# A change to a kernel

A Trainium2 kernel in raw Bass. Each change is traced through the code before it is run; then its result is given, and at the end why.

## The inputs

The reference program's inputs, by name, type and shape:

~~~text
x: float32 [16, 256, 512]
ctx_2048: float32 [16, 256, 512]
g_xattn: float32 [1]
g_ffn: float32 [1]
L0_xattn_time_decay: float32 [512]
L0_xattn_time_first: float32 [512]
L0_ffn_W1: float32 [2048, 512]
L0_ffn_W2: float32 [512, 2048]
L0_ffn_W3: float32 [2048, 512]
~~~

## The kernel

This version passes the check below. Parts that the changes do not touch are left out, as marked.

~~~python
from contextlib import ExitStack
import numpy as np
import concourse.bass as bass
from concourse import mybir
F32 = mybir.dt.float32
F16 = mybir.dt.float16
BF16 = mybir.dt.bfloat16
I32 = mybir.dt.int32
ALU = mybir.AluOpType
ACT = mybir.ActivationFunctionType
P = 128
B, T, D, H = 16, 256, 512, 2048
TOK = 512
NB = TOK // T
CHUNKS = B * T // TOK
RUNS = CHUNKS + 1
KT = D // P
SLOTS = H // P
LAG = 2
HBUF = 4
EPS = 1e-5
F16_MAX = 65504.0
RSQRT_MAGIC = float(0x5F3759DF)
NEWTON = 3
LN_STEPS = 2 + 3 * NEWTON
WP = 4
PW = H // WP
FLYS = (3, 2, 2, 3)
STAT_STEP = [(0, 1), (2, 0), (11, 1), (13, 0)]
FRONT1_END = 11
SPLIT_SLOT = {1: 6, 2: 7, 4: 8, 6: 9, 8: 10, 10: 11}
LO_ON_VECTOR = (2, 3, 4, 5, 7, 9, 11)
def flamingo_block(nc, x_in, v_in, tdf_in, gx_in, gf_in, w1_in, w3_in, w2_in, had_in, out):
    with ExitStack() as ctx:
        def sb(name, shape, dt):
            return ctx.enter_context(nc.sbuf_tensor(name, shape, dt))
        def ps(name, shape):
            return ctx.enter_context(nc.psum_tensor(name, shape, F32))
        def sem(name):
            return ctx.enter_context(nc.semaphore(name))
# ... lines 41 to 47 left out
        ea = sb("ea", [P, KT, TOK], F32)
        eb = sb("eb", [P, KT, TOK], F32)
# ... lines 50 to 65 left out
        had = sb("hadamard", [P, 2, P], F32)
        ones = sb("ones", [P, P], F32)
        cc = sb("cc", [P, 6, KT], F32)
        td, tf, exp_td, decay, bias_a, bias_b = (cc[:, i, :] for i in range(6))
        gt = sb("gt", [P, 4], F32)
        def last_pieces(w):
            return w[:, WP // 2:, :, :].rearrange("p a k n -> p (a k n)").bitcast(F32)
        raw = [x1[:, 1, :, :].rearrange("p k n -> p (k n)"), xn[:, 1, :],
               work[:, 0:4 * TOK], work[:, 4 * TOK:8 * TOK]]
        fw = [(last_pieces(w3h), last_pieces(w3l)), (last_pieces(w1h), last_pieces(w1l))]
        po = ps("po", [P, KT, TOK])
        pg = ps("pg", [P, TOK])
        pl = ps("pl", [P, TOK])
        pst = ps("pst", [P, 2, TOK])
# ... lines 80 to 83 left out
        out_stored = [sem("out_stored0"), sem("out_stored1")]
        ones_set, biases = sem("ones_set"), sem("biases")
        cst_exp, cst_tanh, cst_decay = sem("cst_exp"), sem("cst_tanh"), sem("cst_decay")
        had_mm = sem("had_mm")
        had_read = sem("had_read")
        fly_add, fly_sub = sem("fly_add"), sem("fly_sub")
        raw_hi, raw_clamped = sem("raw_hi"), sem("raw_clamped")
        raw_lo_vector, raw_lo_pool = sem("raw_lo_vector"), sem("raw_lo_pool")
        pair_sum, chan_sum = sem("pair_sum"), sem("chan_sum")
        stat = sem("stat")
        centred, squared, normed = sem("centred"), sem("squared"), sem("normed")
        newton = sem("newton")
        exp_a, exp_b = sem("exp_a"), sem("exp_b")
        weighed = sem("weighed")
        scan_b, scan_a = sem("scan_b"), sem("scan_a")
# ... lines 99 to 105 left out
        down_tail, tail_stored = sem("down_tail"), sem("tail_stored")
        def wait(eng, s, count):
            if not isinstance(count, int) or count > 0:
                eng.wait_ge(s, count)
        class Run:
            def __init__(self, r, par=0, turn=0):
                self.r, self.par, self.turn = r, par, turn
                self.half = isinstance(r, int) and r < 2
                self.cols = slice(r * T, r * T + T) if self.half else slice(0, TOK)
                self.n = T if self.half else TOK
                self.batches = (r,) if self.half else range(NB)
            def previous(self):
                return Run(0) if self.half else Run(self.r - 1, 1 - self.par)
            def tile(self, j):
                return self.r * SLOTS + (j + 1)
            def downs(self, j):
                if self.half and self.r == 0:
                    return j + 1
                return self.r * SLOTS + (j + 1 - LAG)
            def nth(self, k, of):
                return self.r * of + (k + 1)
        def run_loop(eng, body, last=RUNS - 1):
            with eng.Fori(0, (last - 2) // 2) as i:
                for k in range(2):
                    body(Run(i * 2 + (2 + k), 1 - k, i))
        def front_steps(run, j):
            if not run.half:
                ahead = Run(run.r + 1, 1 - run.par, run.turn)
                return [(ahead, j)]
            at, start, end = run.r * SLOTS + j, FRONT1_END + 1, 2 * SLOTS - 1
            return ([(Run(1), e) for e in range(SLOTS) if e * FRONT1_END // (SLOTS - 1) == at] +
                    [(Run(2, 1), e) for e in range(SLOTS)
                     if start + e * (end - start) // (SLOTS - 1) == at])
        pieces = [("w1", 0), ("w3", 0)] + [("w2", q) for q in range(KT)]
        pieces += [(w, p) for p in range(1, WP) for w in ("w1", "w3")]
        W2_0, LATE = 2, 2 + KT
        place = [2, 3] + [0, 1] * (len(pieces) // 2 - 1)
        loads = [place[:n + 1].count(place[n]) for n in range(len(pieces))]
        parts = {"w1": (w1h, w1l), "w3": (w3h, w3l), "w2": (w2h, w2l)}
        def wait_split(eng, n):
            on_vector = sum(m < n for m in LO_ON_VECTOR)
            wait(eng, raw_lo_vector, on_vector)
            wait(eng, raw_lo_pool, n - on_vector)
        def hi_of(n):
            return parts[pieces[n][0]][0][:, pieces[n][1], :, :].rearrange("p a b -> p (a b)")
        def lo_of(n):
            return parts[pieces[n][0]][1][:, pieces[n][1], :, :].rearrange("p a b -> p (a b)")
        def split_source(n):
            q = n - W2_0
            return fw[q % 2][FLYS[q] % 2] if pieces[n][0] == "w2" else raw[place[n]]
        def weights_lo(eng, n, done):
            eng.wait_ge(raw_clamped, n + 1)
            eng.tensor_tensor(lo_of(n), split_source(n), hi_of(n), ALU.subtract).then_inc(done, 1)
        def butterfly(eng, q, stage, op, half, done):
            if stage == 0:
                eng.wait_ge(had_read, KT * q + KT)
                if q >= 2:
                    wait_split(eng, W2_0 + q - 1)
            else:
                eng.wait_ge(fly_add, sum(FLYS[:q]) + stage)
                eng.wait_ge(fly_sub, sum(FLYS[:q]) + stage)
            src, dst = (fw[q % 2][(stage + i) % 2] for i in range(2))
            inner = P << (FLYS[q] - 1 - stage)
            a = src.rearrange("p (o h i) -> p o h i", h=2, i=inner)
            b = dst.rearrange("p (o h i) -> p o h i", h=2, i=inner)
            eng.tensor_tensor(b[:, :, half, :], a[:, :, 0, :], a[:, :, 1, :], op).then_inc(done, 1)
        block = ctx.enter_context(nc.Block())
        @block.sync
        def _(sp):
            raw_in = {"w1": w1_in, "w3": w3_in, "w2": w2_in}
            def load_weights(n):
                if W2_0 + 2 <= n < LATE + 2:
                    sp.wait_ge(had_mm, KT * (n - W2_0 - 1))
                elif n >= LATE + 2:
                    wait_split(sp, n - 1)
                w, p = pieces[n]
                sp.dma_start(raw[place[n]], raw_in[w][p]).then_inc(raw_loaded[place[n]], 16)
            def load_half(dst, src, half, loaded):
                cols = slice(half * T, half * T + T)
                sp.dma_start(dst[:, :, cols], src[0][:, :, cols]).then_inc(loaded[half], 16)
            def load(c):
                sp.wait_ge(x1_done, c * KT + KT)
                sp.dma_start(xin[:, :, :], x_in[c]).then_inc(x_loaded, 16)
                sp.wait_ge(num_done, c * KT + KT)
                sp.dma_start(v[:, :, :], v_in[c]).then_inc(v_loaded, 16)
            def store(c, par):
                sp.wait_ge(final, c * KT + KT)
                sp.dma_start(out[c], x1[:, par, :, :]).then_inc(out_stored[par], 16)
            def steady(run):
                store(run.r - 2, 1 - run.par)
                load(run.r + 1)
# ... lines 197 to 218 left out
            for d in range(KT):
                sp.wait_ge(final, CHUNKS * KT - KT + d + 1)
                sp.dma_start(out[CHUNKS - 1][:, d, :], x1[:, 1, d, :]).then_inc(tail_stored, 16)
            sp.wait_ge(out_stored[0], 16 * (CHUNKS // 2))
            sp.wait_ge(out_stored[1], 16 * (CHUNKS // 2 - 1))
            sp.wait_ge(tail_stored, 16 * KT)
        @block.tensor
        def _(pe):
            def statistic(run, k):
                bank = pst[:, k % 2, run.cols]
                if run.half:
                    if k == 0:
                        pe.wait_ge(x_half[run.r], 16)
                    elif k == 2:
                        pe.wait_ge(x1_done, run.nth(KT - 1, KT))
                    else:
                        pe.wait_ge(squared, run.nth(k // 2, 2))
                    src = (xin, eb, x1[:, 0, :, :], eb)[k][:, :, run.cols]
                    for t in range(KT):
                        mm = pe.matmul(bank, ones[:, :], src[:, t, :], start=(t == 0),
                                       stop=(t == KT - 1))
                    mm.then_inc(stat, 1)
                else:
                    pe.wait_ge(chan_sum, run.nth(k, 4) - 8)
                    if k % 2 == 0:
                        pe.wait_ge(centred, run.nth(k // 2, 2) - 1)
                    pe.matmul(bank, ones[:, :], psum2[:, 0, :], start=True, stop=True).then_inc(stat, 1)
            def hadamard(q, g):
                bits = KT - 1 if FLYS[q] == 2 else KT // 2
                n = W2_0 + q
                pe.wait_ge(raw_loaded[place[n]], 16 * loads[n])
                if True:
                    wait(pe, had_read, KT * (q - 1) + g + 1)
                    sources = [s for s in range(KT) if (s ^ g) & ~bits == 0]
                    for s in sources:
                        negated = bin(g & s & bits).count("1") % 2
                        mm = pe.matmul(po[:, g, :], had[:, negated, :],
                                       raw[place[n]][:, s * TOK:(s + 1) * TOK],
                                       start=(s == sources[0]), stop=(s == sources[-1]))
                    mm.then_inc(had_mm, 1)
            def up(run, j, wh, wl, bank, freed, done):
                wait(pe, freed, run.tile(j - 1))
                piece, col = j // (PW // P), j % (PW // P) * P
                for k in range(KT):
                    hi, lo = wh[:, piece, k, col:col + P], wl[:, piece, k, col:col + P]
                    nh, nl = xnh[run.par][:, k, run.cols], xnl[run.par][:, k, run.cols]
                    pe.matmul(bank[:, 0:run.n], hi, nh, start=(k == 0), stop=False)
                    pe.matmul(bank[:, 0:run.n], hi, nl, start=False, stop=False)
                    mm = pe.matmul(bank[:, 0:run.n], lo, nh, start=False, stop=(k == KT - 1))
                mm.then_inc(done, 1)
            def down_tile(run, j, d):
                b, first = j % HBUF, j == 0 and not (run.half and run.r == 1)
                acc, h, l = po[:, d, run.cols], hh[:, b, run.cols], hl[:, b, run.cols]
                pe.matmul(acc, w2h[:, d, j, :], h, start=first, stop=False, skip_group_check=True)
                pe.matmul(acc, w2h[:, d, j, :], l, start=False, stop=False, skip_group_check=True)
                return pe.matmul(acc, w2l[:, d, j, :], h, start=False, stop=(j == SLOTS - 1),
                                 skip_group_check=True)
            def down_product(run, j):
                pe.wait_ge(hid_hi, run.tile(j))
                pe.wait_ge(hid_lo, run.tile(j))
                for d in range(KT):
                    if j == 0 and not run.half:
                        pe.wait_ge(final, run.nth(d, KT) - 2 * KT)
                    mm = down_tile(run, j, d)
                mm.then_inc(down, 1)
            def ffn(run, front=True):
                pe.wait_ge(xn_hi, run.nth(0, 1))
                pe.wait_ge(xn_lo, run.nth(0, 1))
                for j in range(SLOTS):
                    steps = front_steps(run, j) if front else []
                    if run.half and run.r == 0:
                        if j % (PW // P) == 0:
                            wait_split(pe, LATE + 2 * (j * P // PW) if j else W2_0)
                        if j == LAG:
                            wait_split(pe, LATE)
                    up(run, j, w1h, w1l, pg, gated, gate)
                    for ahead, step in steps:
                        if (step, 0) in STAT_STEP:
                            statistic(ahead, STAT_STEP.index((step, 0)))
                    up(run, j, w3h, w3l, pl, hidden, lin)
                    for ahead, step in steps:
                        if (step, 1) in STAT_STEP:
                            statistic(ahead, STAT_STEP.index((step, 1)))
                    if j >= LAG:
                        down_product(run, j - LAG)
                    elif not run.half:
                        down_product(run.previous(), SLOTS - LAG + j)
            pe.wait_ge(ones_set, 1)
            statistic(Run(0), 0)
            statistic(Run(0), 1)
            pe.wait_ge(had_loaded, 16)
            for q in range(2):
                for g in range(KT):
                    hadamard(q, g)
# ... lines 313 to 325 left out
            for d in range(KT):
                for j in range(SLOTS - LAG, SLOTS):
                    pe.wait_ge(hid_hi, last.tile(j))
                    pe.wait_ge(hid_lo, last.tile(j))
                    mm = down_tile(last, j, d)
                mm.then_inc(down_tail, 1)
        @block.scalar
        def _(act):
            def squares(run, k):
                act.wait_ge(centred, run.nth(k, 2))
                act.activation(eb[:, :, run.cols], xc[:, :, run.cols], ACT.Square).then_inc(squared, 1)
            def exps(run, e, bias, done):
                act.wait_ge(normed, run.nth(0, 2))
                for k in range(KT):
                    act.activation(e[:, k, run.cols], xc[:, k, run.cols], ACT.Exp,
                                   bias=bias[:, k:k + 1]).then_inc(done, 1)
            def norm_hi(run):
                act.wait_ge(normed, run.nth(1, 2))
                if not run.half:
                    act.wait_ge(lin, run.tile(-1) - SLOTS)
                act.copy(xnh[run.par][:, :, run.cols], xc[:, :, run.cols]).then_inc(xn_hi, 1)
            def tanh(run, j):
                act.wait_ge(gate, run.tile(j))
                wait(act, gated, run.tile(j - 2))
                act.activation(th[:, j % 2, 0:run.n], pg[:, 0:run.n], ACT.Tanh,
                               scale=0.5).then_inc(tanhed, 1)
            def weights_hi(n):
                if pieces[n][0] == "w2":
                    flown = sum(FLYS[:n - W2_0 + 1])
                    act.wait_ge(fly_add, flown)
                    act.wait_ge(fly_sub, flown)
                else:
                    act.wait_ge(raw_loaded[place[n]], 16 * loads[n])
                if n == LATE + 2:
                    wait_split(act, LATE)
                act.copy(hi_of(n), split_source(n)).then_inc(raw_hi, 1)
            def read_hadamard(q):
                if q >= 2:
                    act.wait_ge(fly_add, sum(FLYS[:q - 1]))
                    act.wait_ge(fly_sub, sum(FLYS[:q - 1]))
                    if FLYS[q - 2] % 2 == 0:
                        wait_split(act, W2_0 + q - 1)
                for g in range(KT):
                    act.wait_ge(had_mm, KT * q + g + 1)
                    act.mul(fw[q % 2][0][:, g * TOK:(g + 1) * TOK], po[:, g, :],
                            float(0.5 / np.sqrt(H))).then_inc(had_read, 1)
            def front_step(run, step):
                if step == 0:
                    squares(run, 0)
                elif step == 3:
                    exps(run, ea, bias_a, exp_a)
                    exps(run, eb, bias_b, exp_b)
                elif step == 11:
                    squares(run, 1)
                elif step == 14:
                    norm_hi(run)
            def ffn(run, front=True):
                for j in range(SLOTS):
                    tanh(run, j)
                    if run.half and run.r == 0:
                        if j == 0:
                            weights_hi(LATE - 1)
                        if j in SPLIT_SLOT:
                            weights_hi(SPLIT_SLOT[j])
                    for ahead, step in front_steps(run, j) if front else []:
                        front_step(ahead, step)
            act.wait_ge(const_loaded, 48)
            act.activation(exp_td, td, ACT.Exp).then_inc(cst_exp, 1)
            act.activation(gt[:, 2:4], gt[:, 0:2], ACT.Tanh).then_inc(cst_tanh, 1)
            act.wait_ge(cst_exp, 1)
            act.activation(decay, exp_td, ACT.Exp, scale=-1.0).then_inc(cst_decay, 1)
            act.wait_ge(biases, 2)
# ... lines 398 to 416 left out
        def _(dve):
            def centre(run, k):
                dve.wait_ge(stat, run.nth(2 * k, 4))
                if k == 0:
                    wait(dve, xn_hi, run.r)
                    wait(dve, xn_lo, run.r)
                else:
                    dve.wait_ge(x1_done, run.nth(KT - 1, KT))
                src = (xin if k == 0 else x1[:, run.par, :, :])[:, :, run.cols]
                mean = pst[:, 0:1, run.cols].to_broadcast([P, KT, run.n])
                dve.tensor_tensor(xc[:, :, run.cols], src, mean, ALU.subtract).then_inc(centred, 1)
            def rsqrt(run, k):
                base = run.r * (2 * LN_STEPS)
                at = k * LN_STEPS
                ve, rs, nt = (buf[:, 0:run.n] for buf in (var_eps, rstd, newton_tmp))
                dve.wait_ge(stat, run.nth(2 * k + 1, 4))
                dve.tensor_scalar(ve, pst[:, 1, run.cols], EPS, None, ALU.add).then_inc(newton, 1)
                dve.wait_ge(newton, base + (at + 1))
                dve.tensor_scalar(rs.bitcast(I32), ve.bitcast(I32), -0.5, RSQRT_MAGIC,
                                  ALU.mult, ALU.add).then_inc(newton, 1)
                for s in range(NEWTON):
                    step = at + 2 + 3 * s
                    dve.wait_ge(newton, base + step)
                    dve.tensor_tensor(nt, rs, rs, ALU.mult).then_inc(newton, 1)
                    dve.wait_ge(newton, base + (step + 1))
                    dve.scalar_tensor_tensor(out=nt, in0=nt, scalar=-0.5, in1=ve,
                                             op0=ALU.mult, op1=ALU.mult).then_inc(newton, 1)
                    dve.wait_ge(newton, base + (step + 2))
                    dve.scalar_tensor_tensor(out=rs, in0=nt, scalar=1.5, in1=rs,
                                             op0=ALU.add, op1=ALU.mult).then_inc(newton, 1)
            def normalise(run, k):
                dve.wait_ge(newton, run.nth(k, 2) * LN_STEPS)
                dve.wait_ge(squared, run.nth(k, 2))
                scale = rstd[:, 0:run.n].unsqueeze(1).to_broadcast([P, KT, run.n])
                dve.tensor_tensor(xc[:, :, run.cols], xc[:, :, run.cols], scale,
                                  ALU.mult).then_inc(normed, 1)
            def weigh(run):
                if run.half:
                    dve.wait_ge(v_half[run.r], 16)
                else:
                    dve.wait_ge(v_loaded, run.r * 16 - 16)
                cols = run.cols
                dve.wait_ge(exp_b, run.nth(KT - 1, KT))
                dve.tensor_tensor(bv[:, :, cols], eb[:, :, cols], v[:, :, cols],
                                  ALU.mult).then_inc(weighed, 1)
                dve.wait_ge(exp_a, run.nth(KT - 1, KT))
                dve.tensor_tensor(v[:, :, cols], ea[:, :, cols], v[:, :, cols],
                                  ALU.mult).then_inc(weighed, 1)
            def scan(run, buf, done):
                dve.wait_ge(weighed, run.nth(1, 2))
                for k in range(KT):
                    for b in run.batches:
                        seq = buf[:, k, b * T:(b + 1) * T]
                        last = dve.tensor_tensor_scan(seq, decay[:, k:k + 1].to_broadcast([P, T]), seq,
                                                      0.0, ALU.mult, ALU.add)
                    last.then_inc(done, 1)
            def reciprocal(run, k):
                dve.wait_ge(den_done, run.nth(k, KT))
                dve.reciprocal(eb[:, k, run.cols], eb[:, k, run.cols]).then_inc(rec_done, 1)
            def residual(run, k):
                dve.wait_ge(y_done, run.nth(k, KT))
                if k == 0 and not run.half:
                    wait_split(dve, len(pieces))
                dve.scalar_tensor_tensor(out=x1[:, run.par, k, run.cols], in0=bv[:, k, run.cols],
                                         scalar=gt[:, 2:3], in1=xin[:, k, run.cols], op0=ALU.mult,
                                         op1=ALU.add).then_inc(x1_done, 1)
            def norm_lo(run):
                dve.wait_ge(xn_hi, run.nth(0, 1))
                dve.tensor_tensor(xnl[run.par][:, :, run.cols], xc[:, :, run.cols],
                                  xnh[run.par][:, :, run.cols], ALU.subtract).then_inc(xn_lo, 1)
            def gate_times(run, j):
                wait(dve, hidden, run.tile(j - 1))
                dve.wait_ge(tanhed, run.tile(j))
                dve.scalar_tensor_tensor(out=ug[:, 0:run.n], in0=th[:, j % 2, 0:run.n], scalar=1.0,
                                         in1=pg[:, 0:run.n], op0=ALU.add,
                                         op1=ALU.mult).then_inc(gated, 1)
            def times_lin(run, j):
                dve.wait_ge(lin, run.tile(j))
                dve.wait_ge(gated, run.tile(j))
                wait(dve, hid_lo, run.tile(j - 2))
                dve.tensor_tensor(hf[:, j % 2, run.cols], ug[:, 0:run.n], pl[:, 0:run.n],
                                  ALU.mult).then_inc(hidden, 1)
            def hidden_hi(run, j):
                if not run.half or j >= HBUF:
                    dve.wait_ge(down, run.downs(j - HBUF))
                dve.wait_ge(hidden, run.tile(j))
                dve.tensor_scalar(hh[:, j % HBUF, run.cols], hf[:, j % 2, run.cols], F16_MAX, -F16_MAX,
                                  ALU.min, ALU.max).then_inc(hid_hi, 1)
            def finish(c, par, d, done, count):
                dve.wait_ge(done, count)
                dve.scalar_tensor_tensor(out=x1[:, par, d, :], in0=po[:, d, :], scalar=gt[:, 3:4],
                                         in1=x1[:, par, d, :], op0=ALU.mult,
                                         op1=ALU.add).then_inc(final, 1)
            def clamp(n):
                dve.wait_ge(raw_hi, n + 1)
                dve.tensor_scalar(hi_of(n), hi_of(n), F16_MAX, -F16_MAX, ALU.min,
                                  ALU.max).then_inc(raw_clamped, 1)
            def sums(q, stage):
                butterfly(dve, q, stage, ALU.add, 0, fly_add)
            def front_step_early(run, step):
                if step == 3:
                    normalise(run, 0)
                if 7 <= step <= 10:
                    reciprocal(run, step - 7)
                if step == 14:
                    normalise(run, 1)
            def front_step_late(run, step):
                if step == 0:
                    centre(run, 0)
                elif step == 2:
                    rsqrt(run, 0)
                elif step == 4:
                    weigh(run)
                elif step == 5:
                    scan(run, ea, scan_b)
                elif step == 6:
                    scan(run, v, scan_a)
                    if not isinstance(run.r, int):
                        dve.wait_ge(out_stored[run.par], run.turn * 16 + 16)
                elif 7 <= step <= 10:
                    residual(run, step - 7)
                elif step == 11:
                    centre(run, 1)
                elif step == 13:
                    rsqrt(run, 1)
                elif step == 14:
                    norm_lo(run)
            def ffn(run, front=True):
                for j in range(SLOTS):
                    steps = front_steps(run, j) if front else []
                    if j == LAG and not run.half:
                        for d in range(KT):
                            finish(run.r - 2, 1 - run.par, d, down, run.downs(-1))
                    gate_times(run, j)
                    if j > 0:
                        hidden_hi(run, j - 1)
                    elif not run.half or run.r > 0:
                        hidden_hi(run.previous(), SLOTS - 1)
                    if run.half and run.r == 0 and j in SPLIT_SLOT:
                        clamp(SPLIT_SLOT[j])
                    for ahead, step in steps[:1]:
                        front_step_early(ahead, step)
                    times_lin(run, j)
                    if run.half and run.r == 0 and j == 0:
                        for stage in range(FLYS[-1]):
                            sums(KT - 1, stage)
                        clamp(LATE - 1)
                        weights_lo(dve, LATE - 1, raw_lo_vector)
                    for ahead, step in steps[:1]:
                        front_step_late(ahead, step)
                    for ahead, step in steps[1:]:
                        front_step_early(ahead, step)
                        front_step_late(ahead, step)
                    if run.half and run.r == 0 and SPLIT_SLOT.get(j) in LO_ON_VECTOR:
                        weights_lo(dve, SPLIT_SLOT[j], raw_lo_vector)
            dve.memset(ones[:, :], 1.0 / D).then_inc(ones_set, 1)
            dve.wait_ge(const_loaded, 48)
            dve.tensor_scalar(bias_a, tf, -1.0, 0.0, ALU.mult, ALU.min).then_inc(biases, 1)
            dve.tensor_scalar(bias_b, tf, 0.0, None, ALU.min).then_inc(biases, 1)
            dve.wait_ge(cst_tanh, 1)
            dve.wait_ge(cst_decay, 1)
            a = Run(0)
            centre(a, 0)
            clamp(0)
            rsqrt(a, 0)
            normalise(a, 0)
            clamp(1)
            sums(0, 0)
            weigh(a)
            scan(a, ea, scan_b)
            scan(a, v, scan_a)
# ... lines 588 to 590 left out
            for k in range(KT):
                residual(a, k)
            sums(0, 2)
            centre(a, 1)
            sums(1, 0)
            sums(1, 1)
            rsqrt(a, 1)
            normalise(a, 1)
            clamp(2)
            norm_lo(a)
            weights_lo(dve, 2, raw_lo_vector)
            sums(2, 0)
            clamp(3)
            weights_lo(dve, 3, raw_lo_vector)
            sums(2, 1)
            clamp(4)
            weights_lo(dve, 4, raw_lo_vector)
            ffn(a)
            ffn(Run(1))
            run_loop(dve, ffn)
            last = Run(RUNS - 1, 1)
# ... lines 612 to 616 left out
        def _(pool):
            def channel_sum(run, k):
                if k == 0:
                    pool.wait_ge(x_loaded, run.r * 16 - 16)
                elif k == 2:
                    pool.wait_ge(x1_done, run.nth(KT - 1, KT))
                else:
                    pool.wait_ge(squared, run.nth(k // 2, 2))
                pool.wait_ge(stat, run.nth(k, 4) - 1)
                src = (xin[:, :, :], eb[:, :, :], x1[:, run.par, :, :], eb[:, :, :])[k]
                pool.tensor_tensor(psum2[:, :, :], src[:, 0:2, :], src[:, 2:4, :],
                                   ALU.add).then_inc(pair_sum, 1)
                pool.wait_ge(pair_sum, run.nth(k, 4) - 8)
                pool.tensor_tensor(psum2[:, 0, :], psum2[:, 0, :], psum2[:, 1, :],
                                   ALU.add).then_inc(chan_sum, 1)
            def add_state(run, k, term, state, scanned, done):
                pool.wait_ge(scanned, run.nth(k, KT))
                t = term[:, k, run.cols].rearrange("p (b t) -> p b t", t=T)
                s = state[:, k, run.cols].rearrange("p (b t) -> p b t", t=T)
                pool.tensor_tensor(t[:, :, 1:T], t[:, :, 1:T], s[:, :, 0:T - 1], ALU.add)
                pool.tensor_tensor(t[:, :, 0:1], t[:, :, 0:1], s[:, :, 0:1],
                                   ALU.add).then_inc(done, 1)
            def quotient(run, k):
                pool.wait_ge(rec_done, run.nth(k, KT))
                pool.wait_ge(num_done, run.nth(k, KT))
                pool.tensor_tensor(bv[:, k, run.cols], bv[:, k, run.cols], eb[:, k, run.cols],
                                   ALU.mult).then_inc(y_done, 1)
            def hidden_lo(run, j):
                if not run.half or j >= HBUF:
                    pool.wait_ge(down, run.downs(j - HBUF))
                pool.wait_ge(hid_hi, run.tile(j))
                pool.tensor_tensor(hl[:, j % HBUF, run.cols], hf[:, j % 2, run.cols],
                                   hh[:, j % HBUF, run.cols], ALU.subtract).then_inc(hid_lo, 1)
            def differences(q, stage):
                butterfly(pool, q, stage, ALU.subtract, 1, fly_sub)
            def front_step(run, step):
                if step == 0 and not run.half:
                    channel_sum(run, 0)
                elif step == 1 and not run.half:
                    channel_sum(run, 1)
                elif step == 6:
                    for k in range(KT):
                        add_state(run, k, eb, ea, scan_b, den_done)
                elif step == 7:
                    for k in range(KT):
                        add_state(run, k, bv, v, scan_a, num_done)
                    quotient(run, 0)
                elif 8 <= step <= 10:
                    quotient(run, step - 7)
                    if step == 10 and not run.half:
                        channel_sum(run, 2)
                elif step == 12 and not run.half:
                    channel_sum(run, 3)
            def ffn(run, front=True):
                for j in range(SLOTS):
                    if run.half and run.r == 0 and j == 0:
                        for stage in range(FLYS[-1]):
                            differences(KT - 1, stage)
                    for ahead, step in front_steps(run, j) if front else []:
                        front_step(ahead, step)
                    if run.half and run.r == 0 and j in SPLIT_SLOT and SPLIT_SLOT[j] not in LO_ON_VECTOR:
                        weights_lo(pool, SPLIT_SLOT[j], raw_lo_pool)
                    if j > 0:
                        hidden_lo(run, j - 1)
                    elif not run.half or run.r > 0:
                        hidden_lo(run.previous(), SLOTS - 1)
            a = Run(0)
            weights_lo(pool, 0, raw_lo_pool)
            weights_lo(pool, 1, raw_lo_pool)
            differences(0, 0)
            for k in range(KT):
                add_state(a, k, eb, ea, scan_b, den_done)
# ... lines 689 to 703 left out
def kernel(x, ctx_2048, g_xattn, g_ffn, L0_xattn_time_decay, L0_xattn_time_first,
# ... lines 705 to 707 left out
    def chunked(a):
        return np.ascontiguousarray(
            np.asarray(a).reshape(CHUNKS, TOK, KT, P).transpose(0, 3, 2, 1))
    def up_layout(w):
        return np.ascontiguousarray(
            np.asarray(w).reshape(WP, PW, KT, P).transpose(0, 3, 2, 1).reshape(WP, P, KT * PW))
# ... lines 714 to 716 left out
    had = np.ones((1, 1), np.float32)
    while had.shape[0] < P:
        had = np.block([[had, had], [had, -had]])
# ... lines 720 to 726 left out
    args = [nc.dram_tensor(name, a.shape, F32, kind="ExternalInput").ap() for name, a in arrays.items()]
    out = nc.dram_tensor("out_t", (CHUNKS, P, KT, TOK), F32, kind="ExternalOutput").ap()
# ... lines 729 to 732 left out
~~~

## The check

Each version is built for the chip and then run in the instruction-level simulator with its race detector on. The run must end, and the outputs must be finite and agree with the reference within bounds. A version can fail by a data race, a semaphore race, a deadlock, NaN or inf, wrong values, a read of memory that it has not written, or a refusal by the build. The simulator fills memory that was never written with NaN and refuses most reads of bytes that still belong to an earlier tile.

## Change 1, to the kernel above

~~~diff
--- before.py
+++ after.py
@@ -22,13 +22,15 @@
 F16_MAX = 65504.0
 RSQRT_MAGIC = float(0x5F3759DF)
 NEWTON = 3
+NEWTON_FIRST = 2
 LN_STEPS = 2 + 3 * NEWTON
 WP = 4
 PW = H // WP
-FLYS = (3, 2, 2, 3)
+FLYS = (3, 2, 2, 2)
 STAT_STEP = [(0, 1), (2, 0), (11, 1), (13, 0)]
-FRONT1_END = 11
-SPLIT_SLOT = {1: 6, 2: 7, 4: 8, 6: 9, 8: 10, 10: 11}
+FRONT1_AT = (0, 0, 1, 2, 4, 4, 5, 5, 6, 7, 7, 9, 9, 10, 11, 11)
+FRONT2_AT = (12, 13, 15, 16, 18, 19, 20, 22, 23, 24, 25, 27, 28, 29, 30, 31)
+SPLIT_SLOT = {1: 6, 2: 7, 3: 8, 5: 9, 6: 10, 8: 11}
 LO_ON_VECTOR = (2, 3, 4, 5, 7, 9, 11)
 def flamingo_block(nc, x_in, v_in, tdf_in, gx_in, gf_in, w1_in, w3_in, w2_in, had_in, out):
     with ExitStack() as ctx:
@@ -132,10 +134,9 @@
             if not run.half:
                 ahead = Run(run.r + 1, 1 - run.par, run.turn)
                 return [(ahead, j)]
-            at, start, end = run.r * SLOTS + j, FRONT1_END + 1, 2 * SLOTS - 1
-            return ([(Run(1), e) for e in range(SLOTS) if e * FRONT1_END // (SLOTS - 1) == at] +
-                    [(Run(2, 1), e) for e in range(SLOTS)
-                     if start + e * (end - start) // (SLOTS - 1) == at])
+            at = run.r * SLOTS + j
+            return ([(Run(1), step) for step in range(SLOTS) if FRONT1_AT[step] == at] +
+                    [(Run(2, 1), step) for step in range(SLOTS) if FRONT2_AT[step] == at])
         pieces = [("w1", 0), ("w3", 0)] + [("w2", q) for q in range(KT)]
         pieces += [(w, p) for p in range(1, WP) for w in ("w1", "w3")]
         W2_0, LATE = 2, 2 + KT
@@ -247,15 +248,14 @@
                 bits = KT - 1 if FLYS[q] == 2 else KT // 2
                 n = W2_0 + q
                 pe.wait_ge(raw_loaded[place[n]], 16 * loads[n])
-                if True:
-                    wait(pe, had_read, KT * (q - 1) + g + 1)
-                    sources = [s for s in range(KT) if (s ^ g) & ~bits == 0]
-                    for s in sources:
-                        negated = bin(g & s & bits).count("1") % 2
-                        mm = pe.matmul(po[:, g, :], had[:, negated, :],
-                                       raw[place[n]][:, s * TOK:(s + 1) * TOK],
-                                       start=(s == sources[0]), stop=(s == sources[-1]))
-                    mm.then_inc(had_mm, 1)
+                wait(pe, had_read, KT * (q - 1) + g + 1)
+                sources = [s for s in range(KT) if (s ^ g) & ~bits == 0]
+                for s in sources:
+                    negated = bin(g & s & bits).count("1") % 2
+                    mm = pe.matmul(po[:, g, :], had[:, negated, :],
+                                   raw[place[n]][:, s * TOK:(s + 1) * TOK],
+                                   start=(s == sources[0]), stop=(s == sources[-1]))
+                mm.then_inc(had_mm, 1)
             def up(run, j, wh, wl, bank, freed, done):
                 wait(pe, freed, run.tile(j - 1))
                 piece, col = j // (PW // P), j % (PW // P) * P
@@ -281,6 +281,10 @@
                         pe.wait_ge(final, run.nth(d, KT) - 2 * KT)
                     mm = down_tile(run, j, d)
                 mm.then_inc(down, 1)
+            def statistics(steps, place):
+                for ahead, step in steps:
+                    if (step, place) in STAT_STEP:
+                        statistic(ahead, STAT_STEP.index((step, place)))
             def ffn(run, front=True):
                 pe.wait_ge(xn_hi, run.nth(0, 1))
                 pe.wait_ge(xn_lo, run.nth(0, 1))
@@ -292,17 +296,18 @@
                         if j == LAG:
                             wait_split(pe, LATE)
                     up(run, j, w1h, w1l, pg, gated, gate)
-                    for ahead, step in steps:
-                        if (step, 0) in STAT_STEP:
-                            statistic(ahead, STAT_STEP.index((step, 0)))
+                    if not run.half:
+                        statistics(steps, 0)
                     up(run, j, w3h, w3l, pl, hidden, lin)
-                    for ahead, step in steps:
-                        if (step, 1) in STAT_STEP:
-                            statistic(ahead, STAT_STEP.index((step, 1)))
+                    if not run.half:
+                        statistics(steps, 1)
                     if j >= LAG:
                         down_product(run, j - LAG)
                     elif not run.half:
                         down_product(run.previous(), SLOTS - LAG + j)
+                    if run.half:
+                        statistics(steps, 0)
+                        statistics(steps, 1)
             pe.wait_ge(ones_set, 1)
             statistic(Run(0), 0)
             statistic(Run(0), 1)
@@ -372,9 +377,6 @@
             def front_step(run, step):
                 if step == 0:
                     squares(run, 0)
-                elif step == 3:
-                    exps(run, ea, bias_a, exp_a)
-                    exps(run, eb, bias_b, exp_b)
                 elif step == 11:
                     squares(run, 1)
                 elif step == 14:
@@ -382,13 +384,22 @@
             def ffn(run, front=True):
                 for j in range(SLOTS):
                     tanh(run, j)
+                    for ahead, step in front_steps(run, j) if front else []:
+                        front_step(ahead, step)
+                        if step == 3 and not run.half:
+                            exps(ahead, eb, bias_b, exp_b)
+                            exps(ahead, ea, bias_a, exp_a)
+                        elif step == 4 and run.half:
+                            exps(ahead, ea, bias_a, exp_a)
+                    if run.half and j > 0:
+                        for ahead, step in front_steps(run, j - 1):
+                            if step == 3:
+                                exps(ahead, eb, bias_b, exp_b)
                     if run.half and run.r == 0:
                         if j == 0:
                             weights_hi(LATE - 1)
                         if j in SPLIT_SLOT:
                             weights_hi(SPLIT_SLOT[j])
-                    for ahead, step in front_steps(run, j) if front else []:
-                        front_step(ahead, step)
             act.wait_ge(const_loaded, 48)
             act.activation(exp_td, td, ACT.Exp).then_inc(cst_exp, 1)
             act.activation(gt[:, 2:4], gt[:, 0:2], ACT.Tanh).then_inc(cst_tanh, 1)
@@ -425,16 +436,17 @@
                 src = (xin if k == 0 else x1[:, run.par, :, :])[:, :, run.cols]
                 mean = pst[:, 0:1, run.cols].to_broadcast([P, KT, run.n])
                 dve.tensor_tensor(xc[:, :, run.cols], src, mean, ALU.subtract).then_inc(centred, 1)
-            def rsqrt(run, k):
+            def rsqrt(run, k, steps):
                 base = run.r * (2 * LN_STEPS)
                 at = k * LN_STEPS
                 ve, rs, nt = (buf[:, 0:run.n] for buf in (var_eps, rstd, newton_tmp))
-                dve.wait_ge(stat, run.nth(2 * k + 1, 4))
-                dve.tensor_scalar(ve, pst[:, 1, run.cols], EPS, None, ALU.add).then_inc(newton, 1)
-                dve.wait_ge(newton, base + (at + 1))
-                dve.tensor_scalar(rs.bitcast(I32), ve.bitcast(I32), -0.5, RSQRT_MAGIC,
-                                  ALU.mult, ALU.add).then_inc(newton, 1)
-                for s in range(NEWTON):
+                if 0 in steps:
+                    dve.wait_ge(stat, run.nth(2 * k + 1, 4))
+                    dve.tensor_scalar(ve, pst[:, 1, run.cols], EPS, None, ALU.add).then_inc(newton, 1)
+                    dve.wait_ge(newton, base + (at + 1))
+                    dve.tensor_scalar(rs.bitcast(I32), ve.bitcast(I32), -0.5, RSQRT_MAGIC,
+                                      ALU.mult, ALU.add).then_inc(newton, 1)
+                for s in steps:
                     step = at + 2 + 3 * s
                     dve.wait_ge(newton, base + step)
                     dve.tensor_tensor(nt, rs, rs, ALU.mult).then_inc(newton, 1)
@@ -513,34 +525,38 @@
                                   ALU.max).then_inc(raw_clamped, 1)
             def sums(q, stage):
                 butterfly(dve, q, stage, ALU.add, 0, fly_add)
-            def front_step_early(run, step):
-                if step == 3:
-                    normalise(run, 0)
-                if 7 <= step <= 10:
-                    reciprocal(run, step - 7)
-                if step == 14:
-                    normalise(run, 1)
-            def front_step_late(run, step):
-                if step == 0:
-                    centre(run, 0)
-                elif step == 2:
-                    rsqrt(run, 0)
-                elif step == 4:
-                    weigh(run)
-                elif step == 5:
-                    scan(run, ea, scan_b)
-                elif step == 6:
-                    scan(run, v, scan_a)
-                    if not isinstance(run.r, int):
-                        dve.wait_ge(out_stored[run.par], run.turn * 16 + 16)
-                elif 7 <= step <= 10:
-                    residual(run, step - 7)
-                elif step == 11:
-                    centre(run, 1)
-                elif step == 13:
-                    rsqrt(run, 1)
-                elif step == 14:
-                    norm_lo(run)
+            def front_step(run, step, early, late, first_newton):
+                if early:
+                    if step == 3:
+                        rsqrt(run, 0, range(first_newton, NEWTON))
+                        normalise(run, 0)
+                    elif 7 <= step <= 10:
+                        reciprocal(run, step - 7)
+                    elif step == 14:
+                        rsqrt(run, 1, range(first_newton, NEWTON))
+                        normalise(run, 1)
+                if late:
+                    if step == 0:
+                        centre(run, 0)
+                    elif step == 2:
+                        rsqrt(run, 0, range(first_newton))
+                    elif step == 4:
+                        weigh(run)
+                    elif step == 5:
+                        scan(run, ea, scan_b)
+                    elif step == 6:
+                        scan(run, v, scan_a)
+                        if not isinstance(run.r, int):
+                            dve.wait_ge(out_stored[run.par], run.turn * 16 + 16)
+                    elif 9 <= step <= 10:
+                        residual(run, 2 * step - 18)
+                        residual(run, 2 * step - 17)
+                    elif step == 11:
+                        centre(run, 1)
+                    elif step == 13:
+                        rsqrt(run, 1, range(first_newton))
+                    elif step == 14:
+                        norm_lo(run)
             def ffn(run, front=True):
                 for j in range(SLOTS):
                     steps = front_steps(run, j) if front else []
@@ -552,23 +568,24 @@
                         hidden_hi(run, j - 1)
                     elif not run.half or run.r > 0:
                         hidden_hi(run.previous(), SLOTS - 1)
-                    if run.half and run.r == 0 and j in SPLIT_SLOT:
-                        clamp(SPLIT_SLOT[j])
-                    for ahead, step in steps[:1]:
-                        front_step_early(ahead, step)
+                    if not run.half:
+                        for ahead, step in steps:
+                            front_step(ahead, step, True, False, NEWTON)
                     times_lin(run, j)
+                    for ahead, step in steps:
+                        if run.half:
+                            front_step(ahead, step, True, True, NEWTON_FIRST)
+                        else:
+                            front_step(ahead, step, False, True, NEWTON)
                     if run.half and run.r == 0 and j == 0:
                         for stage in range(FLYS[-1]):
                             sums(KT - 1, stage)
                         clamp(LATE - 1)
                         weights_lo(dve, LATE - 1, raw_lo_vector)
-                    for ahead, step in steps[:1]:
-                        front_step_late(ahead, step)
-                    for ahead, step in steps[1:]:
-                        front_step_early(ahead, step)
-                        front_step_late(ahead, step)
-                    if run.half and run.r == 0 and SPLIT_SLOT.get(j) in LO_ON_VECTOR:
-                        weights_lo(dve, SPLIT_SLOT[j], raw_lo_vector)
+                    if run.half and run.r == 0 and j in SPLIT_SLOT:
+                        clamp(SPLIT_SLOT[j])
+                        if SPLIT_SLOT[j] in LO_ON_VECTOR:
+                            weights_lo(dve, SPLIT_SLOT[j], raw_lo_vector)
             dve.memset(ones[:, :], 1.0 / D).then_inc(ones_set, 1)
             dve.wait_ge(const_loaded, 48)
             dve.tensor_scalar(bias_a, tf, -1.0, 0.0, ALU.mult, ALU.min).then_inc(biases, 1)
@@ -578,7 +595,7 @@
             a = Run(0)
             centre(a, 0)
             clamp(0)
-            rsqrt(a, 0)
+            rsqrt(a, 0, range(NEWTON))
             normalise(a, 0)
             clamp(1)
             sums(0, 0)
@@ -594,15 +611,18 @@
             centre(a, 1)
             sums(1, 0)
             sums(1, 1)
-            rsqrt(a, 1)
+            rsqrt(a, 1, range(NEWTON))
             normalise(a, 1)
             clamp(2)
             norm_lo(a)
+            for stage in range(2, FLYS[1]):
+                sums(1, stage)
             weights_lo(dve, 2, raw_lo_vector)
             sums(2, 0)
             clamp(3)
             weights_lo(dve, 3, raw_lo_vector)
-            sums(2, 1)
+            for stage in range(1, FLYS[2]):
+                sums(2, stage)
             clamp(4)
             weights_lo(dve, 4, raw_lo_vector)
             ffn(a)
@@ -650,9 +670,7 @@
             def differences(q, stage):
                 butterfly(pool, q, stage, ALU.subtract, 1, fly_sub)
             def front_step(run, step):
-                if step == 0 and not run.half:
-                    channel_sum(run, 0)
-                elif step == 1 and not run.half:
+                if step == 1 and not run.half:
                     channel_sum(run, 1)
                 elif step == 6:
                     for k in range(KT):
@@ -667,19 +685,31 @@
                         channel_sum(run, 2)
                 elif step == 12 and not run.half:
                     channel_sum(run, 3)
+            def last_lo(run, j):
+                if j > 0:
+                    hidden_lo(run, j - 1)
+                elif not run.half or run.r > 0:
+                    hidden_lo(run.previous(), SLOTS - 1)
             def ffn(run, front=True):
                 for j in range(SLOTS):
-                    if run.half and run.r == 0 and j == 0:
-                        for stage in range(FLYS[-1]):
-                            differences(KT - 1, stage)
-                    for ahead, step in front_steps(run, j) if front else []:
-                        front_step(ahead, step)
-                    if run.half and run.r == 0 and j in SPLIT_SLOT and SPLIT_SLOT[j] not in LO_ON_VECTOR:
-                        weights_lo(pool, SPLIT_SLOT[j], raw_lo_pool)
-                    if j > 0:
-                        hidden_lo(run, j - 1)
-                    elif not run.half or run.r > 0:
-                        hidden_lo(run.previous(), SLOTS - 1)
+                    if run.half:
+                        last_lo(run, j)
+                        if run.r == 0 and j == 0:
+                            for stage in range(FLYS[-1]):
+                                differences(KT - 1, stage)
+                        for ahead, step in front_steps(run, j):
+                            front_step(ahead, step)
+                        for ahead, step in front_steps(run, j + 1):
+                            if step == 0 and not ahead.half:
+                                channel_sum(ahead, 0)
+                        if run.r == 0 and j in SPLIT_SLOT and SPLIT_SLOT[j] not in LO_ON_VECTOR:
+                            weights_lo(pool, SPLIT_SLOT[j], raw_lo_pool)
+                    else:
+                        for ahead, step in front_steps(run, j) if front else []:
+                            if step == 0:
+                                channel_sum(ahead, 0)
+                            front_step(ahead, step)
+                        last_lo(run, j)
             a = Run(0)
             weights_lo(pool, 0, raw_lo_pool)
             weights_lo(pool, 1, raw_lo_pool)
~~~

### Trace

1. The hunks in diff order.
- Constants: `NEWTON_FIRST = 2`, `FLYS[3]` from 3 to 2, tables `FRONT1_AT` and `FRONT2_AT`, and `SPLIT_SLOT` moved earlier.
- `front_steps`: table lookup.
- `hadamard`: `if True` removed.
- Tensor `ffn`: in half runs the statistics move to the slot's end (`pst`, `stat`).
- Scalar: the exponentials are split (`ea`, `eb`), and weight copies come after the front steps.
- Vector: `rsqrt` takes a step range; residuals are paired at steps 9 and 10; in half runs all front work follows `times_lin`; the clamp moves late.
- Vector start: loops over `FLYS[1]` and `FLYS[2]`.
- Pool: in half runs `hidden_lo` comes first, and `channel_sum(0)` runs one slot early (`psum2`).

2. `FLYS[3] = 2` gives `bits = 3` for q=3, so each `po[:, g, :]` sums four sources. The signs come from `bin(g & s & bits)`, as at q=1 and q=2. That covers both block bits. The butterflies use inner 256 then 128, which covers the two bits inside 512. Together with the 128-wide matrix that is 2048 = 128·4·4, so the transform is complete.

3. Does the split read the right buffer? Stage 0 goes `fw[1][0]` to `fw[1][1]`, and stage 1 goes back. `fw[q % 2][FLYS[q] % 2]` is now `fw[1][0]`, the last destination. Stage 1 overwrites `fw[1][0]` only after `fly_add` and `fly_sub` reach 7+1=8, when both stage-0 reads are complete. `weights_hi(5)` waits for 9, and both engines loop `range(FLYS[-1])`, reaching 9.

4. `fw[1]` lies over w1 pieces 2 and 3, first rewritten by n=8, now at slot 3 instead of 4. `weights_hi(8)` has `if n == LATE + 2: wait_split(act, LATE)`, so splits 0 to 5 are done. The lo write follows the clamp, which follows that copy. n=9 over `fw[0]` comes later on the same engine.

5. Weight deadlines in run 0. The tensor engine waits at j=4 for n<8 (slots 1, 2), at j=8 for n<10 (slots 3, 5), and at j=12 for n<12 (slots 6, 8). Each split ends before the slot that needs it. From n=8 on, the load for n waits for split n-2: n=11 needs n=9 at slot 5, and n=10 needs n=8 at slot 3. The sync engine's issue order of these loads is left out; a load placed behind `load(1)` would matter, but nothing printed shows that.

6. Slot 0 of run 0 carries Run(1) steps 0 and 1. Tensor: both `up` calls, then statistic 0 takes `stat` to 5. Vector: after `times_lin(0)`, `centre` waits for 5 and takes `centred` to 3. Scalar: `tanh(0)`, then squares waits for 3, then `weights_hi(5)`. Pool runs its two differences without waiting for any of that. Vector then does sums, and `clamp(5)` waits `raw_hi` 6. No cycle closes.

7. Slots 1 and 2: can the Newton split lose a count? Run(1) has base 22. Slot 1 waits `stat` 6, issued by the tensor engine at the end of slot 1 after `squared` 3 from slot 0. Two set-up operations plus two Newton steps bring `newton` to 30. Slot 2 runs s=2: `step` = 8, so its first wait is 30; three more give 33, and `normalise` waits `run.nth(0, 2) * LN_STEPS` = 33. For k=1, `at` = 11 ends at 44. In full runs `range(NEWTON, NEWTON)` is empty and 0 is not in it. `var_eps` must survive a slot; its declaration is left out, but no printed operation other than `rsqrt` names it.

8. Slots 3 to 5. Step 3 of Run(1) is at slot 2, so `eb` is written at slot 3 under `front_steps(run, j - 1)`; `ea` follows at slot 4 with step 4. `weigh` at slot 4 waits `exp_b` 8, then `exp_a` 8; `exp_b` is issued at slot 3, and `exp_a` at slot 4 after `tanh(4)`, whose gate comes earlier. For Run(2), step 3 is slot 16 (j=0 of Run(1)), `eb` slot 17, `ea` slot 18, `weigh` slot 18. No step 3 falls on j=15, so none is dropped at the run boundary.

9. Could the later exponentials race with another user of `xc` or `eb`? The next write of `xc`, `centre(1)`, waits `x1_done`, which needs `y_done`, `rec_done`, `den_done`, `scan_b`, `weighed` and so both exponentials. `eb` is overwritten only after `normed`, which follows the `stat` of the matmul that used the squares. For Run(2), `chan_sum` stands between the Pool read and that `stat`.

10. Slots 5 to 7. Vector at slot 5 does `scan(v)`, then `reciprocal(0)` waiting `den_done` 5. Pool at slot 5 does `hidden_lo(4)`, whose `hid_hi` precedes the scan, then step 6 supplies `den_done`, then step 7 waits `scan_a`. Slot 7: residuals 0 and 1 need quotient 1 from slot 6. Residual 2 needs quotient 2, whose `rec_done` was issued just before. Residual 3 follows `reciprocal(3)`. `2 * step - 18` and `2 * step - 17` cover 0,1 and 2,3 in order.

11. In full runs, step 9's late residuals need quotients 0 and 1 from Pool steps 7 and 8; step 10 needs quotient 3, after `reciprocal(3)` in the early half. Pool's `channel_sum(2)` comes after that quotient, so its `x1_done` wait is met. Residual k=0 of Run(2) keeps `wait_split(dve, len(pieces))`, guarding `x1[:, 1]` as `raw[0]`.

12. `channel_sum(Run 2, 0)` is now reached at Pool slot 11 through `front_steps(run, j + 1)`. It waits `x_loaded` 16 (the load follows `x1_done` 8, slot 7) and `stat` 8 (Run(1)'s last, slot 10). Tensor's statistic 0 at slot 12 waits `chan_sum` 1 and `centred` 4. At j=15 the lookups 16 and 32 hold no step 0, so it runs exactly once. Run(2)'s statistics 1, 2 and 3 at slots 15, 27 and 29 follow channel sums at slots 13, 25 and 28.

13. `pst` banks: the Trainium skill's PSUM page calls same-bank access by two engines at once a collision. Bank 0 is rewritten at slot 9 after `x1_done` 8, which lies after `centre(0)`; at slot 12 after `centred` 4. Bank 1's statistic 3 waits `squared` 4, reached through `centre(1)`, behind `rsqrt(0)`. Its Run(2) successor needs `squared` 5, behind `rsqrt(1)` of Run(1). Every reuse has a wait chain.

14. Does Pool's new order block? `hidden_lo(j-1)` waits for `hid_hi` issued in Vector slot j before its front work, and for `down` of tile j-5, already issued. Vector's `times_lin(j)` needs only `hid_lo(j-2)`. The parameter `place` in `statistics` shadows the list locally only. `FRONT1_END` has no other printed use.

15. No fault found. The riskiest new access is the earlier overwrite of w1 piece 2 while `fw[1][0]` serves as the w2 source; `wait_split(act, LATE)` closes it. The remaining doubt is the left-out load order and buffer declarations. The forecast is a pass.

Verdict before the run: it passes the check (chance of passing: 87 in 100).

### Result

The version passed the check.

## Why change 1 passed

A near version deadlocked:

~~~text
DeadlockException: Deadlock detected!
simulate(): machine quiescent with 54 timeline(s) still parked — deadlock:
  core 0 I-1013: parked on SemWait { wait: SyncWait { sync_type: semaphore, id: 150, ant_name: Some("gated"), wait_mode: sem_ge_imm, wait_value: Some(19), wait_reg: None }, receive_overhead_ns: 29 }
  core 0 I-1031: parked on DeviceAcq
~~~

From that version to this one (the hunks that bear on the fault; 4 others are left out):

~~~diff
--- before.py
+++ after.py
@@ -23,13 +23,13 @@
 RSQRT_MAGIC = float(0x5F3759DF)
 NEWTON = 3
-NEWTON_A = 2
+NEWTON_FIRST = 2
 LN_STEPS = 2 + 3 * NEWTON
 WP = 4
 PW = H // WP
-FLYS = (3, 2, 2, 3)
+FLYS = (3, 2, 2, 2)
 STAT_STEP = [(0, 1), (2, 0), (11, 1), (13, 0)]
 FRONT1_AT = (0, 0, 1, 2, 4, 4, 5, 5, 6, 7, 7, 9, 9, 10, 11, 11)
-FRONT2_AT = (12, 13, 14, 15, 17, 18, 19, 20, 21, 22, 23, 25, 26, 28, 29, 31)
-SPLIT_SLOT = {1: 6, 2: 7, 4: 8, 6: 9, 8: 10, 10: 11}
+FRONT2_AT = (12, 13, 15, 16, 18, 19, 20, 22, 23, 24, 25, 27, 28, 29, 30, 31)
+SPLIT_SLOT = {1: 6, 2: 7, 3: 8, 5: 9, 6: 10, 8: 11}
 LO_ON_VECTOR = (2, 3, 4, 5, 7, 9, 11)
 def flamingo_block(nc, x_in, v_in, tdf_in, gx_in, gf_in, w1_in, w3_in, w2_in, had_in, out):
~~~

Run(2)'s front work starts inside the two half runs. The easiest place to break it is the new one-slot delay of the `eb` exponentials. The code issues them under `if run.half and j > 0:`, for `front_steps(run, j - 1)` with `step == 3`. A step 3 placed on slot 15, which is j=15 of Run(0), would therefore be skipped: the next slot is j=0 of Run(1), where `j > 0` is false.

The passing table puts Run(2)'s step 3 on slot 16, so `eb` is issued at slot 17, before `weigh` at slot 18.

The near version has `FRONT2_AT = (12, 13, 14, 15, 17, ...`, with step 3 on slot 15 and step 4 on slot 17. `exp_b` then stays at 8. `weigh` of Run(2), at j=1 of Run(1), waits `run.nth(KT - 1, KT)` = 12. Vector has issued `gate_times` for j=1, which takes `gated` to 18, and it stops there.

At j=3 of Run(1) the tensor engine waits `run.tile(2)` = 19, the value in the message. The message does not name the engine, so that pairing is likely. The rule comes from the code: each awaited increment must be issued.

The trace in hindsight. The forecast was right. Step 8 decided it: "No step 3 falls on j=15, so none is dropped at the run boundary". The near version places step 3 exactly there. Step 15 names another access, the overwrite of w1 piece 2, as the riskiest. That access is sound by `wait_split(act, LATE)`, but it is not where the near version broke. One sentence of step 6 is false: Pool does not run both differences "without waiting for any of that". Its stage 1 waits for `fly_add` 8, which Vector issues in `sums(KT - 1, 0)` only after `centre` of Run(1). Still no cycle closes, because `centre` does not wait for Pool's differences. Step 5 left the load order open because the lines are not printed, and step 7 left the declaration of `var_eps` open. The pass settles both for the simulator; a run on the chip is not run.

To carry over. When work is delayed one slot by looking up the previous slot under `j > 0`, check that no table entry of the delayed step sits on the last slot of a run, since its increment would never be issued.
